# A change to a kernel

A Trainium2 kernel in raw Bass. Each change is traced through the code before it is run; then its result is given, and at the end why.

## The inputs

From the reference program:

~~~python
kernel_name = 'mk_prb_d1_jaxref_r8_406f87'
_drawn_inputs = setup_inputs
def setup_inputs(seed: int=0):
    np.random.seed(seed)
    _w = jnp.asarray
    def _L0_attn_setup():
        import jax, jax.numpy as jnp
        import numpy as np
        D_MODEL = 128
        H = 16
        BZ = 64
        key = jax.random.key(seed)
        ks = jax.random.split(key, 9)
        B, N = (4, 512)
        s = 1.0 / np.sqrt(D_MODEL)
        x = jax.random.normal(ks[0], (B, N, D_MODEL), jnp.float32)
        Wq = jax.random.normal(ks[1], (D_MODEL, D_MODEL), jnp.float32) * s
        Wk = jax.random.normal(ks[2], (D_MODEL, D_MODEL), jnp.float32) * s
        Wv = jax.random.normal(ks[3], (D_MODEL, D_MODEL), jnp.float32) * s
        Wo = jax.random.normal(ks[4], (D_MODEL, D_MODEL), jnp.float32) * s
        bq = jax.random.normal(ks[5], (D_MODEL,), jnp.float32) * 0.01
        bk = jax.random.normal(ks[6], (D_MODEL,), jnp.float32) * 0.01
        bv = jax.random.normal(ks[7], (D_MODEL,), jnp.float32) * 0.01
        bo = jax.random.normal(ks[8], (D_MODEL,), jnp.float32) * 0.01
        return {'x': x, 'Wq': Wq, 'bq': bq, 'Wk': Wk, 'bk': bk, 'Wv': Wv, 'bv': bv, 'Wo': Wo, 'bo': bo}
    _L0_attn_in = _L0_attn_setup()
    def _L0_ffn_setup():
        import jax, jax.numpy as jnp
        import numpy as np
        BS, L, D = (4, 256, 128)
        H, E, K = (8, 16, 2)
        HD = D // H
        I = 512 // H
        key = jax.random.key(seed)
        ks = jax.random.split(key, 10)
        s = lambda k, shp, fan: jax.random.normal(k, shp, jnp.float32) / np.sqrt(fan)
        return {'x': jax.random.normal(ks[0], (BS, L, D), jnp.float32), 'Wm': s(ks[1], (D, D), D), 'bm': jnp.zeros((D,), jnp.float32), 'expert_emb': jax.random.normal(ks[2], (HD, E), jnp.float32), 'W1': s(ks[3], (E, HD, I), HD), 'b1': jnp.zeros((E, I), jnp.float32), 'W2': s(ks[4], (E, I, HD), I), 'b2': jnp.zeros((E, HD), jnp.float32), 'Wo': s(ks[5], (D, D), D), 'bo': jnp.zeros((D,), jnp.float32)}
    _L0_ffn_in = _L0_ffn_setup()
    _d = {'L0_attn_x': _L0_attn_in['x'], 'L0_attn_Wq': _L0_attn_in['Wq'], 'L0_attn_bq': _L0_attn_in['bq'], 'L0_attn_Wk': _L0_attn_in['Wk'], 'L0_attn_bk': _L0_attn_in['bk'], 'L0_attn_Wv': _L0_attn_in['Wv'], 'L0_attn_bv': _L0_attn_in['bv'], 'L0_attn_Wo': _L0_attn_in['Wo'], 'L0_attn_bo': _L0_attn_in['bo'], 'L0_ffn_Wm': _L0_ffn_in['Wm'], 'L0_ffn_bm': _L0_ffn_in['bm'], 'L0_ffn_expert_emb': _L0_ffn_in['expert_emb'], 'L0_ffn_W1': _L0_ffn_in['W1'], 'L0_ffn_b1': _L0_ffn_in['b1'], 'L0_ffn_W2': _L0_ffn_in['W2'], 'L0_ffn_b2': _L0_ffn_in['b2'], 'L0_ffn_Wo': _L0_ffn_in['Wo'], 'L0_ffn_bo': _L0_ffn_in['bo']}
    _x0 = _d['L0_attn_x']
    _d['L0_attn_x'] = jax.random.normal(jax.random.fold_in(jax.random.key(seed), 1), (16, 512, 128), dtype=_x0.dtype)
    del _x0
    return _d
def setup_inputs(seed=0):
    import zlib
    import numpy as np
    out = dict(_drawn_inputs(seed))
    spreads = {'L0_ffn_bm': (0.0, 0.1),
     'L0_ffn_b1': (0.0, 0.1),
     'L0_ffn_b2': (0.0, 0.1),
     'L0_ffn_bo': (0.0, 0.1)}
    factors = {'L0_attn_bq': 38.231, 'L0_attn_bk': 64.0, 'L0_attn_bv': 5.843, 'L0_attn_bo': 6.164}
    for name, (base, spread) in spreads.items():
        noise = np.random.default_rng([zlib.crc32(name.encode()), seed]).standard_normal(out[name].shape)
        drawn = base * np.exp(spread * noise) if base else spread * noise
        out[name] = jnp.asarray(drawn.astype(out[name].dtype))
    for name, factor in factors.items():
        out[name] = (out[name] * factor).astype(out[name].dtype)
    return out
~~~

## The kernel

This version passes the check below. Parts that the changes do not touch are left out, as marked.

~~~python
from contextlib import ExitStack
import concourse.bass as bass
from concourse import mybir
F32 = mybir.dt.float32
BF16 = mybir.dt.bfloat16
U32 = mybir.dt.uint32
ALU = mybir.AluOpType
ACT = mybir.ActivationFunctionType
AX = mybir.AxisListType
B, N, D = 16, 512, 128
P = 128
NT = N // P
AH, AD = 16, 8
NG = AH // 2
BZ = 64
NBK = N // BZ
FH, FD = 8, 16
NE, HID = 16, 64
NTILE = NE * HID // P
# ... lines 20 to 26 stand in the diff
FFN_ROWS = len(TERMS) * FD
GATE_ROWS = 3 * NE
BIG = 3.0e38
HEAD_ORDER = [0, 2, 4, 6, 1, 3, 5, 7]
GROUPS = FH * NTILE // 2
# ... lines 32 to 34 left out
PAIR_WIDTH = sum(UNIT_WIDTH)
# ... lines 36 to 40 left out
def key_range(i):
    if i == 0:
        return 0, N
# ... lines 44 to 55 stand in the diff
class Count:
    def __init__(self):
        self.base, self.n = 0, 0
    def up(self, k=1):
        self.n += k
        return self.base + self.n
    @property
    def now(self):
        return self.base + self.n
# ... lines 65 to 79 stand in the diff
def program(nc, x, wq, bq, wk, bk, wv, bv, wo_a, wm, bm, emb, w1b1, w2, b2, wo_f, bo_a, bo_f,
            ident_d, gate_spread_d, head_sum_d, den_spread_d, rank_d, minus_d, out):
    with ExitStack() as ctx:
# ... lines 83 to 86 left out
        def sem(name):
            return ctx.enter_context(nc.semaphore(name))
        wq_sb, wk_sb, wv_sb, wm_sb, wof_sb = (sb(n, [P, D]) for n in ("wq", "wk", "wv", "wm", "wof"))
# ... lines 90 to 125 left out
        q_parts, k_parts, t_parts, g_parts = (sb(n, [P, 3, N], BF16) for n in
                                              ("q_parts", "k_parts", "t_parts", "g_parts"))
# ... lines 128 to 133 left out
        q_st = sb("q_st", [P, NG, N], BF16)
        k_st = sb("k_st", [P, 2, NG, N], BF16)
        k_dg = sb("k_dg", [P, NG, 2 * N], BF16)
        v_dg = sb("v_dg", [P, NBK, NG, 32])
# ... lines 138 to 148 left out
        u_bank, g_bank, s_bank, c_bank = (ps(n, [P, N]) for n in ("u_bank", "g_bank", "s_bank", "c_bank"))
        const_in = sem("const_in")
        made = sem("made")
        w1_split = sem("w1_split")
        w1_in = sem("w1_in")
        x_in, xr_in = sem("x_in"), sem("xr_in")
# ... lines 155 to 161 stand in the diff
        ring_full, ring_free = sem("ring_full"), sem("ring_free")
        u_full, u_free = sem("u_full"), sem("u_free")
        g_full, g_free = sem("g_full"), sem("g_free")
        s_full, s_free = sem("s_full"), sem("s_free")
        c_full, c_free = sem("c_full"), sem("c_free")
        hid_ready, gated_ready, prob_ready = sem("hid_ready"), sem("gated_ready"), sem("prob_ready")
        comb_ready, o_ready, on_ready = sem("comb_ready"), sem("o_ready"), sem("on_ready")
        k_turn, kd_in, halves_added = sem("k_turn"), sem("kd_in"), sem("halves_added")
        xb_ready, y_out = sem("xb_ready"), sem("y_out")
        dve_done, act_done, pool_done = sem("dve_done"), sem("act_done"), sem("pool_done")
        x_rows = x.rearrange("(b t p) d -> b p t d", p=P, t=NT)
        out_rows = out.rearrange("(b t p) d -> b p t d", p=P, t=NT)
        loads = [
            (wm_sb[:, :], wm), (ident[:, :], ident_d), (wq_sb[:, :], wq), (wk_sb[:, :], wk),
# ... lines 176 to 186 left out
        def _(sp):
            x_used, xr_used, c_seen, ring_seen = Count(), Count(), Count(), Count()
            q_s, k_s, t_s, g_s, m_s = Count(), Count(), Count(), Count(), Count()
            counts = [x_used, xr_used, c_seen, ring_seen, q_s, k_s, t_s, g_s, m_s]
            def load_x(b):
# ... lines 192 to 221 stand in the diff
                        r = HALF * ab + AD * s
                        sp.dma_start(k_dg[r:r + AD, :, N * ab:N * (ab + 1)],
                                     k_turned[HALF * ab:HALF * (ab + 1), part, :]).then_inc(kd_in, 16)
            def place_max():
                for h in range(2):
                    sp.wait_ge(m_split, m_s.up())
                    for ab in range(2):
                        for part in range(3):
                            r = HALF * ab + QK_ROWS + part
                            sp.dma_start(q_st[r:r + 1, 4 * h:4 * h + 4, :],
                                         m_parts[:, h, part, HALF * ab:HALF * (ab + 1)]).then_inc(m_in, 16)
                ring_seen.up(GROUPS + 2 * NG)
            def store(b):
                sp.wait_ge(c_free, c_seen.up(OUT_C))
                sp.dma_start(out_rows[b], y[:, :, :]).then_inc(y_out, 16)
            def prologue():
                load_x(0)
                for dst, src in loads:
                    sp.dma_start(dst, src).then_inc(const_in, 16)
                sp.wait_ge(made, N_MADE)
                for ab in range(2):
                    r = HALF * ab + QK_ROWS
                    sp.dma_start(k_dg[r:r + 3, :, N * ab:N * (ab + 1)], minus_d).then_inc(w1_in, 16)
                sp.wait_ge(w1_split, 1)
                for s, (_, part) in enumerate(TERMS):
                    sp.dma_start(w1_st[FD * s:FD * (s + 1), :], w1parts[0:FD, part, :]).then_inc(w1_in, 16)
# ... lines 248 to 279 stand in the diff
            def power():
                pool.wait_ge(var_ready, var_s.up())
                nc.gpsimd.tensor_tensor(rstd[:, :], var_eps[:, :], minus_half[:, :], ALU.pow).then_inc(rstd_ready, 1)
            zeros = zero_col[:, :].broadcast_to([P, N])
            def split(src, parts, done):
                link(nc.gpsimd.tensor_tensor(parts[:, 0, :], src, zeros, ALU.add))
                link(nc.gpsimd.tensor_tensor(qk_tmp[:, :], src, parts[:, 0, :], ALU.subtract))
# ... lines 287 to 313 stand in the diff
                nc.gpsimd.memset(q_st[:, :, :].bitcast(U32), 0).then_inc(made, 1)
                nc.gpsimd.memset(k_st[:, :, :, :].bitcast(U32), 0).then_inc(made, 1)
                nc.gpsimd.memset(k_dg[:, :, :].bitcast(U32), 0).then_inc(made, 1)
                pool.wait_ge(const_in, 16 * len(loads))
                pool.wait_ge(made, N_MADE)
# ... lines 319 to 341 stand in the diff
            ring_s, l2_s, g_s, s_s, c_s, o1_s = (Count() for _ in range(6))
            counts = [ring_s, l2_s, g_s, s_s, c_s, o1_s]
            def take_xnT():
                act.wait_ge(s_full, s_s.up())
                nc.scalar.activation(xnT[:, :], s_bank[:, :], ACT.Identity).then_inc(s_free, 1)
            def gate_exp():
                act.wait_ge(s_free, s_s.up())
# ... lines 349 to 355 stand in the diff
                act.wait_ge(c_full, c_s.up())
                nc.scalar.activation(k32[:, :], c_bank[:, :], ACT.Identity, bias=bias3[:, 1:2]).then_inc(c_free, 1)
            def copy_gates(n):
                act.wait_ge(g_full, g_s.up())
# ... lines 360 to 366 stand in the diff
                        if gi >= G_RING and gi % 2 == 0:
# ... lines 368 to 389 stand in the diff
                        at = n * UNIT_WIDTH[0]
# ... lines 391 to 410 stand in the diff
            step = Count()
            x_s, r_s, sf, cf, uf, gf, pz_s = (Count() for _ in range(7))
            m_s, t_s, g_s, t_in_s, g_in_s, m_in_s, xb_s, y_s, comb_s, v_s, o_s = (Count() for _ in range(11))
            counts = [step, x_s, r_s, sf, cf, uf, gf, pz_s, m_s, t_s, g_s, t_in_s, g_in_s, m_in_s, xb_s, y_s,
                      comb_s, v_s, o_s]
            def link(ins):
                ins.then_inc(dve_done, 1)
                dve.wait_ge(dve_done, step.up())
# ... lines 419 to 423 left out
            def norm_stats():
                dve.wait_ge(x_in, x_s.up(16))
                for j in range(NT):
                    ins = nc.vector.bn_stats(stats[:, j, :], xt[:, j, :])
                link(ins)
                nc.vector.tensor_copy(idle[:, :], bias3[:, 0:1])
                for j in range(NT):
                    ins = nc.vector.bn_aggr(mean_var[:, j, :], stats[:, j, :])
                link(ins)
                nc.vector.tensor_scalar(var_eps[:, :], mean_var[:, :, 1], EPS, None, ALU.add).then_inc(var_ready, 1)
            def normalise():
                dve.wait_ge(rstd_ready, r_s.up())
                for j in range(NT):
                    ins = nc.vector.tensor_scalar(xn[:, j, :], xt[:, j, :], mean_var[:, j, 0:1], rstd[:, j:j + 1],
                                                  ALU.subtract, ALU.mult)
                ins.then_inc(xn_ready, 1)
# ... lines 440 to 445 stand in the diff
                split(t32[:, :], t_parts, dve_tmp[:, :], t_split)
                dve.wait_ge(t_split, t_s.up())
            R = NT * FH // 4
            def by_expert(t):
                return t[:, :].rearrange("p (r e h) -> p r h e", r=R, h=4)
# ... lines 451 to 461 stand in the diff
                        link(nc.vector.scalar_tensor_tensor(c1[:, :], z[:, :], 0.0, rank[:, :], ALU.is_equal, ALU.mult))
                    else:
                        link(nc.vector.scalar_tensor_tensor(z2[:, :], one1[:, :], -BIG, z[:, :], ALU.mult, ALU.add))
                        link(nc.vector.tensor_reduce(per_head(1, False), by_expert(z2), AX.X, ALU.max))
                        link(nc.vector.tensor_tensor(by_expert(one2), by_expert(z2), per_head(1), ALU.is_equal))
                        link(nc.vector.tensor_tensor(c1[:, :], one2[:, :], rank[:, :], ALU.mult))
                    link(nc.vector.tensor_reduce(per_head(2 + n, False), by_expert(c1), AX.X, ALU.max))
                    link(nc.vector.tensor_tensor(by_expert(one), by_expert(c1), per_head(2 + n), ALU.is_equal))
                link(nc.vector.tensor_tensor(c1[:, :], one1[:, :], one2[:, :], ALU.add))
                dve.wait_ge(pz_ready, pz_s.up())
                link(nc.vector.tensor_reduce(per_head(4, False), by_expert(pz), AX.X, ALU.add))
                link(nc.vector.reciprocal(top[:, 5, :], top[:, 4, :]))
                link(nc.vector.tensor_tensor(z2[:, :], pz[:, :], c1[:, :], ALU.mult))
                nc.vector.tensor_tensor(by_expert(c1), by_expert(z2), per_head(5), ALU.mult).then_inc(gate_ready, 1)
            def take_gates():
                dve.wait_ge(s_full, sf.up())
                nc.vector.tensor_copy(gT32[:, :], s_bank[:, :]).then_inc(s_free, 1)
                dve.wait_ge(s_free, sf.now)
                wait(dve, g_in, g_in_s.now)
                g_in_s.up(16 * 6)
                split(gT32[:, :], g_parts, dve_tmp[:, :], g_split)
                dve.wait_ge(g_split, g_s.up())
            def take_v():
                dve.wait_ge(s_full, sf.up())
                for m in range(NBK):
                    for ab in range(2):
                        rows = slice(HALF * ab, HALF * (ab + 1))
                        src = s_bank[rows, m * HALF:(m + 1) * HALF].rearrange("p (g d) -> p g d", d=AD)
                        bias = bv_sb[rows, HALF * ab:HALF * (ab + 1)].rearrange("p (g d) -> p g d", d=AD)
                        ins = nc.vector.tensor_tensor(v_dg[rows, m, :, 16 * ab:16 * ab + AD], src, bias, ALU.add)
                ins.then_inc(s_free, 1)
            def take_max(g, c):
                bank, full, free, cnt = ((s_bank, s_full, s_free, sf), (c_bank, c_full, c_free, cf))[c % 2]
# ... lines 495 to 501 left out
            def take_mT(h):
                rows = slice(0, MXR)
                dve.wait_ge(s_full, sf.up())
                nc.vector.tensor_copy(mT32[:, :], s_bank[rows, 0:P]).then_inc(s_free, 1)
                dve.wait_ge(s_free, sf.now)
                wait(dve, m_in, m_in_s.now)
                m_in_s.up(16 * 6)
                split(mT32[:, :], m_parts[:, h, :, :], m_tmp[:, :], m_split)
                dve.wait_ge(m_split, m_s.up())
# ... lines 511 to 514 left out
            def take_comb():
                dve.wait_ge(c_full, cf.up())
                nc.vector.tensor_copy(combT[:, :], c_bank[:, :]).then_inc(c_free, 1)
            def take_o(grp):
                bank, full, free = ((u_bank, u_full, u_free), (g_bank, g_full, g_free))[grp]
                dve.wait_ge(full, uf.up() if grp == 0 else gf.now)
                nc.vector.tensor_copy(o_sb[:, grp, :], bank[:, :]).then_inc(free, 1)
            def normalise_o(grp):
                bank, full, free, cnt = ((c_bank, c_full, c_free, cf), (s_bank, s_full, s_free, sf))[grp]
                dve.wait_ge(full, cnt.up())
                nc.vector.reciprocal(rden[:, grp, :], bank[:, :]).then_inc(free, 1)
                dve.wait_ge(free, cnt.now)
                nc.vector.tensor_tensor(o_sb[:, grp, :], o_sb[:, grp, :], rden[:, grp, :], ALU.mult).then_inc(on_ready, 1)
            def finish():
                dve.wait_ge(xb_ready, xb_s.up())
                wait(dve, y_out, y_s.now)
                y_s.up(16)
# ... lines 532 to 538 stand in the diff
                        normalise_o(0)
                    if gi == 4:
                        if with_out:
                            take_o(1)
                        take_v()
                        if with_out:
# ... lines 545 to 550 stand in the diff
                    if gi >= LAG and (gi - LAG) % 2 == 0:
                        gate_half(half)
                        half += 1
                    for chunk in rest:
# ... lines 555 to 560 stand in the diff
                nc.vector.memset(v_dg[:, :, :, :], 0.0).then_inc(made, 1)
                nc.vector.memset(mx[0][:, :], 0.0)
                nc.vector.memset(mx[1][:, :], 0.0)
                dve.wait_ge(made, N_MADE)
                for ab in range(2):
                    rows = slice(HALF * ab, HALF * (ab + 1))
                    ins = nc.vector.memset(v_dg[rows, :, :, 16 * ab + AD:16 * ab + AD + 1], 1.0)
                link(ins)
                dve.wait_ge(const_in, 16 * len(loads))
                norm_stats()
                split(w1raw, w1parts, w1tmp, w1_split)
# ... lines 572 to 598 stand in the diff
                    normalise_o(0)
                    normalise_o(1)
                    finish()
            over_batches(dve, counts, prologue, body)
# ... lines 603 to 612 stand in the diff
            def turn_xn():
                pe.wait_ge(xn_ready, xn_s.up())
                claim(s_free, s_uses)
# ... lines 616 to 629 stand in the diff
                ins.then_inc(s_full, 1)
            def turn_gates():
                pe.wait_ge(gate_ready, gate_s.up())
                claim(s_free, s_uses)
# ... lines 634 to 636 left out
            def values():
                claim(s_free, s_uses)
                for m in range(NBK):
                    for ab in range(2):
                        ins = mm(s_bank[HALF * ab:HALF * (ab + 1), m * HALF:(m + 1) * HALF],
                                 xnT[:, m * BZ:(m + 1) * BZ], wv_sb[:, HALF * ab:HALF * (ab + 1)], start=True, stop=True)
                ins.then_inc(s_full, 1)
            def score_chunk(g, c):
                bank, full, free, uses = ((s_bank, s_full, s_free, s_uses), (c_bank, c_full, c_free, c_uses))[c % 2]
                claim(free, uses)
                for i, col in CHUNKS[c]:
                    lo, hi = key_range(i)
                    for ab in range(2):
                        ins = mm(bank[HALF * ab:HALF * (ab + 1), col:col + hi - lo],
                                 q_st[:, g, i * BZ:(i + 1) * BZ], k_st[:, ab, g, lo:hi], start=True, stop=True)
                ins.then_inc(full, 1)
            def turn_max(h):
                pe.wait_ge(c_free, c_uses.now)
                claim(s_free, s_uses)
                nc.tensor.transpose(s_bank[:, 0:P], mx[h][:, :], ident[:, :]).then_inc(s_full, 1)
            def hidden(gi):
                h = HEAD_ORDER[gi // 4]
                for a in range(2):
                    t = 2 * (gi % 4) + a
                    ins = mm(ring[:, gi % 2, a, :], w1_st[:, t * P:(t + 1) * P], t_st[:, h, :], start=True, stop=True)
                ins.then_inc(ring_full, 1)
            def second(n):
                h, u = HEAD_ORDER[n // 2], n % 2
                claim(g_free, g_uses)
                mm(g_bank[:, :], gate_spread[0:HALF + GATE_ROWS, 2 * (h % 2) + u, :], g_st[0:HALF + GATE_ROWS, h // 2, :],
                   start=True, stop=True).then_inc(g_full, 1)
                claim(u_free, u_uses)
                pe.wait_ge(hid_ready, hid_s.now + 2 * (n + 1))
# ... lines 670 to 674 left out
            def combine():
                pe.wait_ge(halves_added, added_s.up(FH))
                claim(c_free, c_uses)
                mm(c_bank[:, :], b2_sb[:, :], gT32[:, :], start=True, stop=False, skip_group_check=True)
                for group in range(2):
                    for q in range(4):
                        ins = mm(c_bank[32 * q:32 * (q + 1), :], head_sum[:, group, :], gated[:, 8 * group + 2 * q, :],
                                 start=False, stop=(group == 1), skip_group_check=True)
                ins.then_inc(c_full, 1)
# ... lines 684 to 691 left out
            def attend(grp, ms):
# ... lines 693 to 695 left out
                for m in ms:
                    for lo, width in query_runs(m):
                        n = next(k for k in range(2) if m in [a for a, _ in UNITS[k]])
# ... lines 699 to 706 left out
            def spread_den(grp):
                bank, full, free, uses = ((c_bank, c_full, c_free, c_uses), (s_bank, s_full, s_free, s_uses))[grp]
                claim(free, uses)
                pe.wait_ge((u_free, g_free)[grp], (u_uses, g_uses)[grp].now)
                mm(bank[:, :], den_spread[:, :], o_sb[:, grp, :], start=True, stop=True).then_inc(full, 1)
            def project_out():
                claim(c_free, c_uses)
                pe.wait_ge(on_ready, on_s.up(2))
                for j in range(NT):
                    tok = slice(j * P, (j + 1) * P)
                    mm(c_bank[:, tok], combT[:, tok], wof_sb[:, :], start=True, stop=False)
# ... lines 718 to 724 stand in the diff
                        if gi == 0:
                            pe.wait_ge(t_in, t_in_s.up(16 * len(TERMS)))
                        if gi < 2:
                            if with_out:
                                pe.wait_ge(prob_ready, prob_s.now + gi - 1)
                        else:
                            pe.wait_ge(hid_ready, hid_s.now + gi - 1)
                        hidden(gi)
                    if with_out:
                        if gi < 4:
                            attend(1, [2 * gi, 2 * gi + 1])
                            if gi == 0:
                                spread_den(0)
                        if gi == OUT_AT:
                            project_out()
                    if gi == 4:
                        values()
                        if with_out:
                            spread_den(1)
# ... lines 744 to 750 stand in the diff
                    if gi >= LAG and (gi - LAG) % 2 == 0:
                        second(half)
                        half += 1
                    for chunk in rest:
# ... lines 755 to 760 stand in the diff
                pe.wait_ge(made, N_MADE)
                turn_xn()
# ... lines 763 to 774 stand in the diff
                    for n in range(2):
                        if g == 0:
                            pe.wait_ge(hid_ready, hid_s.now + n - 1)
# ... lines 778 to 796 stand in the diff
                        attend(0, [2 * (g - 4), 2 * (g - 4) + 1])
# ... lines 798 to 804 stand in the diff
                    spread_den(0)
                    spread_den(1)
                    project_out()
            over_batches(pe, counts, prologue, body)
def kernel(**inputs):
# ... lines 810 to 816 left out
    def pair_cols(w):
        return w.reshape(-1, NG, 2, AD).transpose(0, 2, 3, 1).reshape(-1, D)
    wv = a["L0_attn_Wv"].reshape(D, NG, 2, AD).transpose(0, 2, 1, 3).reshape(D, D)
    bv = a["L0_attn_bv"].reshape(NG, 2, AD).transpose(1, 0, 2).reshape(1, D)
    wo_a = _np.zeros((4, 2, 16, 2, D), f32)
    wo_a[:, :, :AD] = a["L0_attn_Wo"].reshape(2, 4, 2, AD, D).transpose(1, 2, 3, 0, 4)
# ... lines 823 to 826 left out
    for hp in range(FH // 2):
        for ab in range(2):
            emb[:, hp, ab, ab, :, hp] = a["L0_ffn_expert_emb"]
            b2[ab, :, hp, hp, ab, :] = a["L0_ffn_b2"]
# ... lines 831 to 835 left out
    gate_spread = _np.zeros((2, HALF, 2, 2, NE // 2, FD), _ml.bfloat16)
    for ab in range(2):
        for part in range(3):
            for e in range(NE):
                gate_spread[ab, NE * part + e, ab, e // 8, e % 8, :] = 1
    head_sum = _np.zeros((NE // 2, FD, 2, 2, FD), f32)
    for o in range(FD):
        for ab in range(2):
            head_sum[:, o, ab, ab, o] = 1
    den_spread = _np.zeros((8, 16, 8, 16), f32)
    for k in range(8):
        den_spread[k, AD, k, :] = 1
    arrays = {
        "x": a["L0_attn_x"].reshape(B * N, D),
# ... lines 850 to 857 left out
        "minus": _np.full((3, NG * N), -1, _ml.bfloat16),
# ... lines 859 to 865 left out
    args.append(nc.dram_tensor("out_0", (B * N, D), _mybir.dt.from_np(_np.dtype("float32")), kind="ExternalOutput").ap())
    program(nc, *args)
    r = _run(nc, [feed], core_ids=[0])
    return r.results[0]["out_0"].reshape(B, N, D)
~~~

## The check

Each version is built for the chip and then run in the instruction-level simulator with its race detector on. The run must end, and the outputs must be finite and agree with the reference within bounds. A version can fail by a data race, a semaphore race, a deadlock, NaN or inf, wrong values, a read of memory that it has not written, or a refusal by the build. The simulator fills memory that was never written with NaN and refuses most reads of bytes that still belong to an earlier tile.

## Change 1, to the kernel above

~~~diff
--- before.py
+++ after.py
@@ -20,7 +20,7 @@
 EPS = 1e-5
 SCALE = float(AD) ** -0.5
 TERMS = [(0, 0), (0, 1), (0, 2), (1, 0), (1, 1), (2, 0)]
-QK_DMAS = 4 * len(TERMS)
+HEAD_DMAS = 2 * len(TERMS)
 MXR = NG * NBK // 2
 QK_ROWS = len(TERMS) * AD
 HALF = 64
@@ -44,12 +44,15 @@
     return BZ * (i - 1), BZ * min(i + 2, NBK)
 CHUNKS = [[(0, 0)], [(1, 0), (2, 192), (7, 384)], [(3, 0), (4, 192)], [(5, 0), (6, 192)]]
 REDUCES = [[(0, 0, 1, 512)], [(1, 0, 2, 192), (7, 384, 1, 128)], [(3, 0, 2, 192)], [(5, 0, 2, 192)]]
-FIRST_CHUNK = 8
-MAX_AT = (21, GROUPS + 1)
+FIRST_CHUNK = 6
+MAX_AT = (19, GROUPS - 1)
 LAG = 5
 OUT_AT = 8
-PREP_S, PREP_C, OUT_S, OUT_C = 3, 3, 1, 2
-GELU_S, GELU_C, SUM_C = 2 * NG + 3, 2 * NG, 1
+STATS_AT, NORM_AT = 12, 17
+TURN_AT = GROUPS - 2
+T_AT, Q_AT, K_AT = GROUPS, GROUPS + 2, GROUPS + 3
+OUT_S, CHUNK_S, GATES_S = 1, 2 * NG + 2, 1
+OUT_C, CHUNK_C, SUM_C = 2, 2 * NG, 1
 def chunks_at(gi):
     here = [k for k in range(4 * NG) if FIRST_CHUNK + 3 * k // 4 == gi]
     return here[:1], here[1:]
@@ -65,15 +68,16 @@
 def over_batches(eng, counts, prologue, body):
     prologue()
     before = [c.n for c in counts]
-    body(0, True)
+    body(0, True, True)
     per = [c.n - k for c, k in zip(counts, before)]
-    with eng.Fori(1, B - 1, 1) as b:
+    with eng.Fori(1, B - 2, 1) as b:
         for c, k, p in zip(counts, before, per):
             c.base, c.n = b * p + k, 0
-        body(b, True)
+        body(b, True, True)
     for c, k, p in zip(counts, before, per):
-        c.base, c.n = (B - 1) * p + k, 0
-    body(B - 1, False)
+        c.base, c.n = (B - 2) * p + k, 0
+    body(B - 2, True, False)
+    body(B - 1, False, False)
 def wait(eng, sem, value):
     if not (isinstance(value, int) and value <= 0):
         eng.wait_ge(sem, value)
@@ -155,7 +159,7 @@
         var_ready, rstd_ready, xn_ready = sem("var_ready"), sem("rstd_ready"), sem("xn_ready")
         q_split, k_split = sem("q_split"), sem("k_split")
         t_split, g_split, m_split = sem("t_split"), sem("g_split"), sem("m_split")
-        t_in, g_in, qk_in, m_in = sem("t_in"), sem("g_in"), sem("qk_in"), sem("m_in")
+        t_in, g_in, q_in, k_in, m_in = (sem(n) for n in ("t_in", "g_in", "q_in", "k_in", "m_in"))
         pz_ready = sem("pz_ready")
         gate_ready = sem("gate_ready")
         v_ready = sem("v_ready")
@@ -192,30 +196,32 @@
                 wait(sp, xn_ready, x_used.now)
                 x_used.up()
                 sp.dma_start(xt[:, :, :], x_rows[b]).then_inc(x_in, 16)
-            def restack_ffn():
+            def restack_t():
                 sp.wait_ge(t_split, t_s.up())
                 for s, (part, _) in enumerate(TERMS):
                     sp.dma_start(t_st[FD * s:FD * (s + 1), :, :], t_parts[:, part, :]).then_inc(t_in, 16)
+            def restack_k():
+                sp.wait_ge(k_split, k_s.up())
+                for ab in range(2):
+                    for s, (_, part) in enumerate(TERMS):
+                        r = HALF * ab + AD * s
+                        sp.dma_start(k_st[r:r + AD, ab, :, :],
+                                     k_parts[HALF * ab:HALF * (ab + 1), part, :]).then_inc(k_in, 16)
+            def restack_g():
                 sp.wait_ge(g_split, g_s.up())
                 for ab in range(2):
                     for part in range(3):
                         r = HALF * ab + NE * part
                         sp.dma_start(g_st[r:r + NE, :, :],
                                      g_parts[HALF * ab:HALF * (ab + 1), part, :]).then_inc(g_in, 16)
-            def restack_qk():
+            def restack_q():
                 wait(sp, ring_full, ring_seen.now)
                 sp.wait_ge(q_split, q_s.up())
                 for ab in range(2):
                     for s, (part, _) in enumerate(TERMS):
                         r = HALF * ab + AD * s
                         sp.dma_start(q_st[r:r + AD, :, :],
-                                     q_parts[HALF * ab:HALF * (ab + 1), part, :]).then_inc(qk_in, 16)
-                sp.wait_ge(k_split, k_s.up())
-                for ab in range(2):
-                    for s, (_, part) in enumerate(TERMS):
-                        r = HALF * ab + AD * s
-                        sp.dma_start(k_st[r:r + AD, ab, :, :],
-                                     k_parts[HALF * ab:HALF * (ab + 1), part, :]).then_inc(qk_in, 16)
+                                     q_parts[HALF * ab:HALF * (ab + 1), part, :]).then_inc(q_in, 16)
                 sp.wait_ge(k_turn, k_s.now)
                 for ab in range(2):
                     for s, (_, part) in enumerate(TERMS):
@@ -248,32 +254,36 @@
                 for part in range(3):
                     r = FFN_ROWS + part
                     sp.dma_start(w1_st[r:r + 1, :], w1parts[FD:FD + 1, part, :]).then_inc(w1_in, 16)
-                restack_ffn()
-                restack_qk()
+                load_x(1)
+                restack_t()
+                restack_k()
+                restack_g()
+                restack_q()
                 place_max()
-                c_seen.up(PREP_C + GELU_C)
-            def body(b, more):
-                if more:
-                    load_x(b + 1)
+                c_seen.up(3 + CHUNK_C + 3)
+            def body(b, more, more2):
+                if more2:
+                    load_x(b + 2)
                 wait(sp, xb_ready, xr_used.now)
                 xr_used.up()
                 sp.dma_start(xr[:, :, :], x_rows[b]).then_inc(xr_in, 16)
+                if more:
+                    restack_t()
+                    restack_k()
+                    restack_g()
+                    restack_q()
                 c_seen.up(SUM_C)
-                if more:
-                    restack_ffn()
-                    restack_qk()
-                    c_seen.up(PREP_C)
                 store(b)
                 if more:
                     place_max()
-                    c_seen.up(GELU_C)
+                    c_seen.up(CHUNK_C + (3 if more2 else 0))
             over_batches(sp, counts, prologue, body)
             sp.wait_ge(y_out, 16 * B)
         @block.gpsimd
         def _(pool):
             step = Count()
-            var_s, q_s, k_s, xr_s, q_in_s, c_s, kd_in_s, u_s = (Count() for _ in range(8))
-            counts = [step, var_s, q_s, k_s, xr_s, q_in_s, c_s, kd_in_s, u_s]
+            var_s, q_s, k_s, xr_s, q_in_s, k_in_s, c_s, kd_in_s, u_s = (Count() for _ in range(9))
+            counts = [step, var_s, q_s, k_s, xr_s, q_in_s, k_in_s, c_s, kd_in_s, u_s]
             def link(ins):
                 ins.then_inc(pool_done, 1)
                 pool.wait_ge(pool_done, step.up())
@@ -287,27 +297,32 @@
                 link(nc.gpsimd.tensor_tensor(parts[:, 1, :], qk_tmp[:, :], zeros, ALU.add))
                 nc.gpsimd.tensor_tensor(parts[:, 2, :], qk_tmp[:, :], parts[:, 1, :], ALU.subtract).then_inc(done, 1)
             def split_qk():
-                wait(pool, qk_in, q_in_s.now)
-                q_in_s.up(QK_DMAS * 16)
-                pool.wait_ge(c_free, c_s.up(2))
+                wait(pool, q_in, q_in_s.now)
+                q_in_s.up(HEAD_DMAS * 16)
+                pool.wait_ge(c_free, c_s.up())
                 split(q32[:, :], q_parts, q_split)
                 pool.wait_ge(q_split, q_s.up())
+                wait(pool, k_in, k_in_s.now)
+                k_in_s.up(HEAD_DMAS * 16)
                 pool.wait_ge(c_free, c_s.up())
                 split(k32[:, :], k_parts, k_split)
                 pool.wait_ge(k_split, k_s.up())
                 wait(pool, kd_in, kd_in_s.now)
-                kd_in_s.up(16 * 2 * len(TERMS))
+                kd_in_s.up(HEAD_DMAS * 16)
                 for part in range(3):
                     ins = nc.gpsimd.tensor_tensor(
                         k_turned[:, part, :].rearrange("p (k m) -> p m k", m=NBK),
                         k_parts[:, part, :].rearrange("p (m k) -> p m k", m=NBK),
                         zero_col[:, :].unsqueeze(2).broadcast_to([P, NBK, BZ]), ALU.add)
                 ins.then_inc(k_turn, 1)
-            def add_halves():
+            def gelu_phase(early):
                 for j in range(FH):
                     pool.wait_ge(u_free, u_s.up(2))
                     nc.gpsimd.tensor_tensor(gated[:, 2 * j, :], gated[:, 2 * j, :], gated[:, 2 * j + 1, :],
                                             ALU.add).then_inc(halves_added, 1)
+                    if early and j == 1:
+                        power()
+                c_s.up(CHUNK_C + (1 if early else 0))
             def prologue():
                 nc.gpsimd.memset(zero_col[:, :], 0.0).then_inc(made, 1)
                 nc.gpsimd.memset(minus_half[:, :], -0.5).then_inc(made, 1)
@@ -319,23 +334,20 @@
                 nc.gpsimd.tensor_tensor(bo_sb[:, :], bo_two[:, 0, :], bo_two[:, 1, :], ALU.add).then_inc(made, 1)
                 pool.wait_ge(made, N_MADE + 1)
                 power()
+                c_s.up()
                 split_qk()
-                c_s.up(GELU_C)
-                add_halves()
-            def body(b, more):
-                if more:
-                    power()
+                gelu_phase(True)
+            def body(b, more, more2):
                 pool.wait_ge(xr_in, xr_s.up(16))
                 pool.wait_ge(c_free, c_s.now)
                 for j in range(NT):
                     ins = nc.gpsimd.tensor_tensor(xb[:, j, :], xr[:, j, :], bo_sb[:, :], ALU.add)
                 ins.then_inc(xb_ready, 1)
-                c_s.up(SUM_C)
                 if more:
                     split_qk()
-                    c_s.up(OUT_C + GELU_C)
+                    c_s.up(SUM_C + OUT_C)
                     u_s.up()
-                    add_halves()
+                    gelu_phase(more2)
             over_batches(pool, counts, prologue, body)
         @block.scalar
         def _(act):
@@ -349,7 +361,7 @@
                 nc.scalar.activation(pz[:, :], z[:, :], ACT.Exp).then_inc(pz_ready, 1)
                 s_s.up()
             def take_q():
-                act.wait_ge(c_full, c_s.up(2))
+                act.wait_ge(c_full, c_s.up())
                 nc.scalar.activation(q32[:, :], c_bank[:, :], ACT.Identity, bias=bq_scaled[:, :],
                                      scale=SCALE).then_inc(c_free, 1)
             def take_k():
@@ -360,7 +372,9 @@
                 if n >= 2:
                     act.wait_ge(u_free, l2_s.now + n - 1)
                 nc.scalar.activation(gates[:, n % 2, :], g_bank[:, :], ACT.Identity).then_inc(g_free, 1)
-            def gelu_phase():
+            def gelu_phase(early):
+                s_s.up(CHUNK_S)
+                c_s.up(CHUNK_C)
                 for gi in range(GROUPS + LAG):
                     if gi < GROUPS:
                         act.wait_ge(ring_full, ring_s.up())
@@ -368,22 +382,29 @@
                             act.wait_ge(u_full, l2_s.now + (gi - G_RING) // 2 + 1)
                         nc.scalar.activation(hid[:, gi % G_RING, :, :], ring[:, gi % 2, :, :],
                                              ACT.Gelu).then_inc(hid_ready, 1)
+                    if early and gi == TURN_AT:
+                        take_xnT()
                     if gi >= LAG and (gi - LAG) % 2 == 0:
                         copy_gates((gi - LAG) // 2)
+                    if early and gi == Q_AT:
+                        c_s.up()
+                        take_q()
+                    if early and gi == K_AT:
+                        take_k()
                 l2_s.up(2 * FH)
-                s_s.up(GELU_S)
-                c_s.up(GELU_C)
+                s_s.up()
             def prologue():
                 act.wait_ge(const_in, 16 * len(loads))
                 nc.scalar.mul(bq_scaled[:, :], bias3[:, 0:1], SCALE).then_inc(act_done, 1)
                 act.wait_ge(act_done, 1)
                 take_xnT()
                 gate_exp()
+                s_s.up(GATES_S)
+                c_s.up()
                 take_q()
                 take_k()
-                gelu_phase()
-            def body(b, more):
-                c_s.up(SUM_C)
+                gelu_phase(True)
+            def body(b, more, more2):
                 for g in range(NG):
                     for n in range(2):
                         act.wait_ge(ring_full, ring_s.up())
@@ -391,20 +412,15 @@
                         src = ring[:, n, :, :].rearrange("p a n -> p (a n)")[:, 0:UNIT_WIDTH[n]]
                         nc.scalar.activation(prob_half[g // 4][:, g % 4, at:at + UNIT_WIDTH[n]], src,
                                              ACT.Exp).then_inc(prob_ready, 1)
-                    if more and g == 0:
-                        take_xnT()
-                    if more and g == 4:
-                        take_q()
-                    if more and g == 5:
+                    if more and g == 1:
                         gate_exp()
-                    if more and g == 6:
-                        take_k()
+                c_s.up(SUM_C)
                 if more:
-                    s_s.up(OUT_S)
+                    s_s.up(GATES_S + OUT_S)
                     c_s.up(OUT_C)
                     l2_s.up()
                     g_s.up()
-                    gelu_phase()
+                    gelu_phase(more2)
             over_batches(act, counts, prologue, body)
         @block.vector
         def _(dve):
@@ -440,6 +456,7 @@
             def take_t():
                 dve.wait_ge(c_full, cf.up())
                 nc.vector.tensor_scalar(t32[:, :], c_bank[:, :], bias3[:, 2:3], None, ALU.add).then_inc(c_free, 1)
+            def split_t():
                 dve.wait_ge(c_free, cf.now)
                 wait(dve, t_in, t_in_s.now)
                 t_in_s.up(16 * len(TERMS))
@@ -451,11 +468,12 @@
             def per_head(k, spread=True):
                 v = top[:, k, :].rearrange("p (r h) -> p r h", h=4)
                 return v.unsqueeze(3).broadcast_to([P, R, 4, NE]) if spread else v
-            def route():
+            def take_logits():
                 dve.wait_ge(s_full, sf.up())
                 zp = s_bank[:, :].rearrange("p (r e h) -> p r h e", r=R, h=4)
                 link(nc.vector.tensor_reduce(per_head(0, False), zp, AX.X, ALU.max))
                 nc.vector.tensor_tensor(by_expert(z), zp, per_head(0), ALU.subtract).then_inc(s_free, 1)
+            def route():
                 dve.wait_ge(s_free, sf.now)
                 for n, (zz, one) in enumerate([(z, one1), (z2, one2)]):
                     if n == 0:
@@ -532,7 +550,7 @@
                 dve.wait_ge(c_full, cf.up())
                 nc.vector.tensor_tensor(y[:, :, :].rearrange("p t d -> p (t d)"), c_bank[:, :],
                                         xb[:, :, :].rearrange("p t d -> p (t d)"), ALU.add).then_inc(c_free, 1)
-            def gelu_phase(with_out):
+            def gelu_phase(with_out, early):
                 half = 0
                 for gi in range(GROUPS + LAG):
                     if with_out and gi == 0:
@@ -545,6 +563,12 @@
                             normalise_o(1)
                     if with_out and gi == OUT_AT:
                         finish()
+                    if early and gi == STATS_AT:
+                        norm_stats()
+                    if early and gi == NORM_AT:
+                        normalise()
+                    if early and gi == TURN_AT:
+                        sf.up()
                     first, rest = chunks_at(gi)
                     for chunk in first:
                         take_max(chunk // 4, chunk % 4)
@@ -555,6 +579,10 @@
                         take_max(chunk // 4, chunk % 4)
                     if gi in MAX_AT:
                         take_mT(MAX_AT.index(gi))
+                    if early and gi == T_AT:
+                        take_t()
+                if early:
+                    take_logits()
             def prologue():
                 nc.vector.memset(t_st[:, :, :], 1.0).then_inc(made, 1)
                 nc.vector.memset(g_st[:, :, :].bitcast(U32), 0).then_inc(made, 1)
@@ -572,27 +600,23 @@
                 normalise()
                 sf.up()
                 take_t()
+                split_t()
+                take_logits()
                 route()
-                cf.up()
                 take_gates()
-                cf.up()
-                gelu_phase(False)
-            def body(b, more):
+                cf.up(2)
+                gelu_phase(False, True)
+            def body(b, more, more2):
                 if more:
-                    norm_stats()
-                    normalise()
+                    split_t()
+                    route()
+                    cf.up(2)
                 take_comb()
-                if more:
-                    sf.up()
-                    take_t()
-                    route()
-                    cf.up()
                 take_o(0)
                 if more:
                     take_gates()
-                    cf.up()
                     gf.up()
-                    gelu_phase(True)
+                    gelu_phase(True, more2)
                 else:
                     gf.up()
                     take_o(1)
@@ -603,10 +627,11 @@
         @block.tensor
         def _(pe):
             mm = nc.tensor.matmul
+            xnT_at, t_at = [None], [None]
             xn_s, s_uses, c_uses, u_uses, g_uses, ring_uses = (Count() for _ in range(6))
-            gate_s, hid_s, prob_s, added_s, t_in_s, g_in_s, qk_s, m_s, kd_s, on_s = (Count() for _ in range(10))
+            gate_s, hid_s, prob_s, added_s, t_in_s, g_in_s, q_s, k_s, m_s, kd_s, on_s = (Count() for _ in range(11))
             counts = [xn_s, s_uses, c_uses, u_uses, g_uses, ring_uses, gate_s, hid_s, prob_s, added_s, t_in_s, g_in_s,
-                      qk_s, m_s, kd_s, on_s]
+                      q_s, k_s, m_s, kd_s, on_s]
             def claim(free, uses):
                 wait(pe, free, uses.now)
                 uses.up()
@@ -616,14 +641,16 @@
                 for j in range(NT):
                     ins = nc.tensor.transpose(s_bank[:, j * P:(j + 1) * P], xn[:, j, :], ident[:, :])
                 ins.then_inc(s_full, 1)
+                xnT_at[0] = s_uses.now
+            def project_t():
+                pe.wait_ge(s_free, xnT_at[0])
+                project(wm_sb, c_bank, c_free, c_uses, c_full)
+                t_at[0] = c_uses.now
             def project(weight, bank, free, uses, full):
                 claim(free, uses)
                 mm(bank[:, :], weight[:, :], xnT[:, :], start=True, stop=True).then_inc(full, 1)
-            def project_t():
-                wait(pe, s_free, s_uses.now)
-                project(wm_sb, c_bank, c_free, c_uses, c_full)
             def logits():
-                pe.wait_ge(c_free, c_uses.now)
+                pe.wait_ge(c_free, t_at[0])
                 claim(s_free, s_uses)
                 for j in range(NT):
                     ins = mm(s_bank[:, j * P:(j + 1) * P], t32[:, j * P:(j + 1) * P], emb_sb[:, :], start=True, stop=True)
@@ -718,7 +745,7 @@
                     for grp in range(2):
                         ins = mm(c_bank[:, tok], o_sb[:, grp, tok], woa_sb[:, grp, :], start=False, stop=(grp == 1))
                 ins.then_inc(c_full, 1)
-            def gelu_phase(with_out):
+            def gelu_phase(with_out, early):
                 half = 0
                 for gi in range(GROUPS + LAG):
                     if gi < GROUPS:
@@ -744,7 +771,10 @@
                     if gi == LAG:
                         pe.wait_ge(g_in, g_in_s.up(16 * 6))
                     if gi == FIRST_CHUNK:
-                        pe.wait_ge(qk_in, qk_s.up(16 * QK_DMAS))
+                        pe.wait_ge(k_in, k_s.up(16 * HEAD_DMAS))
+                        pe.wait_ge(q_in, q_s.up(16 * HEAD_DMAS))
+                    if early and gi == TURN_AT:
+                        turn_xn()
                     first, rest = chunks_at(gi)
                     for chunk in first:
                         score_chunk(chunk // 4, chunk % 4)
@@ -755,6 +785,14 @@
                         score_chunk(chunk // 4, chunk % 4)
                     if gi in MAX_AT:
                         turn_max(MAX_AT.index(gi))
+                    if early and gi == T_AT:
+                        project_t()
+                    if early and gi == Q_AT:
+                        project(wq_sb, c_bank, c_free, c_uses, c_full)
+                    if early and gi == K_AT:
+                        project(wk_sb, c_bank, c_free, c_uses, c_full)
+                if early:
+                    logits()
                 hid_s.up(GROUPS)
             def prologue():
                 pe.wait_ge(const_in, 16 * len(loads))
@@ -763,12 +801,12 @@
                 project_t()
                 logits()
                 project(wq_sb, c_bank, c_free, c_uses, c_full)
+                project(wk_sb, c_bank, c_free, c_uses, c_full)
                 turn_gates()
-                project(wk_sb, c_bank, c_free, c_uses, c_full)
                 pe.wait_ge(w1_in, 16 * 11)
-                gelu_phase(False)
-            def body(b, more):
-                pe.wait_ge(kd_in, kd_s.up(16 * 2 * len(TERMS)))
+                gelu_phase(False, True)
+            def body(b, more, more2):
+                pe.wait_ge(kd_in, kd_s.up(16 * HEAD_DMAS))
                 for g in range(NG):
                     if g % 4 == 0:
                         pe.wait_ge(m_in, m_s.up(16 * 6))
@@ -778,19 +816,8 @@
                         else:
                             pe.wait_ge(prob_ready, prob_s.now + 2 * g + n - 1)
                         shifted(g, n)
-                    if g == 0:
+                    if g == 1:
                         combine()
-                    if more:
-                        if g == 0:
-                            turn_xn()
-                        if g == 1:
-                            project_t()
-                        if g == 2:
-                            logits()
-                        if g == 3:
-                            project(wq_sb, c_bank, c_free, c_uses, c_full)
-                        if g == 5:
-                            project(wk_sb, c_bank, c_free, c_uses, c_full)
                     if g >= 4:
                         if g == 4:
                             pe.wait_ge(prob_ready, prob_s.now + 8)
@@ -798,7 +825,7 @@
                 prob_s.up(2 * NG)
                 if more:
                     turn_gates()
-                    gelu_phase(True)
+                    gelu_phase(True, more2)
                 else:
                     pe.wait_ge(prob_ready, prob_s.now)
                     attend(1, range(NBK))
~~~

### Trace

1. Diff hunks in order.
- Constants: `HEAD_DMAS` = 12 replaces `QK_DMAS`. `FIRST_CHUNK` = 6 and `MAX_AT` = (19, 31), with GROUPS = 8*8//2 = 32. `STATS_AT` = 12, `NORM_AT` = 17, `TURN_AT` = 30, `T_AT` = 32, `Q_AT` = 34, `K_AT` = 35. `CHUNK_S` = 18, `GATES_S` = 1, `OUT_S` = 1, `CHUNK_C` = 16, `OUT_C` = 2, `SUM_C` = 1.
- `over_batches`: body takes (b, more, more2), and the last two batches are peeled.
- Semaphores: `qk_in` is split into `q_in` and `k_in`.
- SP: separate restack functions in order t, k, g, q, and x loaded two batches ahead.
- Pool: `split_qk` uses two input semaphores, and `power()` moves inside `gelu_phase`.
- Scalar: `take_xnT`, `take_q` and `take_k` move into `gelu_phase`, with new `s_s` and `c_s` skips.
- Vector: `split_t` and `take_logits` are cut out; norm work and `take_t` move into the phase.
- PE: `turn_xn`, the three projections and `logits` move into the phase. `xnT_at` and `t_at` are remembered. `combine` moves to g == 1.

2. Constants and schedule. Chunk k is met at gi = 6 + 3k//4. Chunk 0 is at 6, chunk 15 at 17, chunk 16 at 18, chunk 31 at 29. `turn_max(0)` at 19 follows chunk 15, and `turn_max(1)` at 31 follows chunk 31. `turn_xn` at gi 30 therefore falls after every chunk but before `turn_max(1)`. The loop reaches gi = 36, so T_AT, Q_AT and K_AT are all reached.

3. Prologue, c_bank. PE issues t (use 1), q (2), k (3). DVE `take_t` takes 1. Scalar does `c_s.up()` = 1, then `take_q` waits `c_full` 2 and `take_k` waits 3. Pool does `c_s.up()` = 1, then waits `c_free` 2 and 3. DVE adds `cf.up(2)` = 3. All agree.

4. Prologue, s_bank. PE: `turn_xn` is use 1, `logits` use 2, `turn_gates` use 3. Scalar `take_xnT` waits `s_full` 1 and increments `s_free`. DVE `sf.up()` = 1, `take_logits` waits 2, `take_gates` waits 3. Scalar `gate_exp` waits `s_free` at `s_s.up()` = 2. These three uses proceed.

5. What does the scalar counter hold after `gate_exp`? The context of its hunk shows `nc.scalar.activation(pz[:, :], z[:, :], ACT.Exp).then_inc(pz_ready, 1)` followed by `s_s.up()` and then `def take_q():`. Old line 348 is the wait and 349 and 350 are these two, so nothing lies unseen between them. The trailing `s_s.up()` belongs to `gate_exp` and sets the count to 3, which already stands for `turn_gates`. The new prologue then runs `s_s.up(GATES_S)`, making 4. Is `turn_gates` counted twice?

6. The old totals settle what the trailing up meant. Old body: xnT 1, `gate_exp` 2, `OUT_S` 1, `GELU_S` 19, total 23. Old PE body: `turn_xn`, `logits`, `turn_gates`, `spread_den(1)`, `values`, 16 chunks, 2 `turn_max`, total 23. So the inner up was the gates use, and it is unchanged in the new version.

7. New first `gelu_phase(False, True)` on PE, counting s_bank. It starts at 3 uses. `values` at gi 4 is use 4, since its call stands under `if gi == 4` without a `with_out` test. Chunks with c % 2 == 0 number two per g, so 16 uses: 5 to 20. `turn_max(0)` is among them in order at gi 19, giving 21 uses by the end of gi 29. `turn_xn` at gi 30 is use 22, with `xnT_at` = 22. `turn_max(1)` at gi 31 is use 23, and `logits` use 24.

8. Same phase on scalar: `s_s` is 4 on entry, `s_s.up(CHUNK_S)` gives 22, and at gi == TURN_AT `take_xnT` waits `act.wait_ge(s_full, s_s.up())` = 23. The intended value was 22: 3 + 18 + 1.

9. Can 23 be reached? The 23rd `s_full` increment comes from `turn_max(1)`. That calls `claim(s_free, s_uses)`, which waits `s_free` >= 22. The 22nd `s_free` increment is the one `take_xnT` posts after reading the `turn_xn` output. DVE only skips that use, by `if early and gi == TURN_AT: sf.up()`, and posts nothing for it. Its next use is `take_mT(1)`, which needs `s_full` 23. Scalar waits for PE, PE for scalar, and DVE for PE.

10. Could an unseen line supply one more increment? `take_max` has lines left out, but its releases balanced the old claims and are not changed. `s_full` rises once per PE use, and the printed uses give 22 before `turn_max(1)`. The batch total confirms the slip: new scalar body 1 + 1 + 2 + 18 + 1 + 1 = 24, against PE 1 + 1 + 1 + 16 + 1 + 1 + 1 + 1 = 23.

11. Does PE reach gi 30 without another fault? `norm_stats` at gi 12 needs x of batch 1. `load_x(1)` stands in the SP prologue before `restack_t`, waits for the first `xn_ready` (posted after the reads of `xt`), and so loads safely. `turn_xn` of batch 0 is long finished before `normalise` at gi 17: `take_t`, which DVE has passed, needs `xnT`. So `xn` is free to overwrite.

12. Pool `power()` after j == 1 waits `u_free` 4, which `second(3)` at gi 11 supports. `var_ready` comes at gi 12, and DVE waits `rstd_ready` only at gi 17. Pool's j == 1 has no need of gi 17, so there is no cycle. PE's gi 30 `turn_xn` waits `xn_ready` 2, posted at gi 17.

13. Restacking order. SP waits `k_split` before `g_split`. `k_split` needs q and k projected, which PE now issues before `turn_gates`, so `restack_g` is reached. At gi 5 PE waits `g_in` 96, and at gi 6 `k_in` and `q_in` 192 each; all are issued in the SP prologue. `place_max` follows `kd_in` work. No earlier stop appears.

14. Races before the stop: `t32` is rewritten only by the early `take_t` at gi 32, never reached. `xnT` would be rewritten by `take_xnT` after `values` has read it, and this write is not reached either. `rstd` and `mean_var` are rewritten after `normalise` of batch 0 has completed through `xn_ready` and the chain behind it.

15. Weighing. The double count of the gates use makes `take_xnT` wait for `s_full` 23 while its own release gates that increment. It depends on no timing and arises in the prologue's phase, before any output is stored. Nothing seen fails before it, so the forecast is a hang of scalar, PE and vector at gi 30 and 31.

Verdict before the run: it deadlocks (chance of passing: 3 in 100).

### Result

The version deadlocked.

~~~text
DeadlockException: Deadlock detected!
simulate(): machine quiescent with 11 timeline(s) still parked — deadlock:
  Core 0: ACT waits for PE, PE waits for ACT.
  The program has branches, so an instruction said to be still to come may never run.
  Core 0: ACT is stuck at I-795 (Activation, kernel.py:358): s_full (Sem128) is 22 and must be >= 23. PE I-3148 (Matmult, kernel.py:683) would add 1, but PE is stuck at it; 69 more instructions would add to it.
  Core 0: PE is stuck at I-3148 (Matmult, kernel.py:683): s_free (Sem129) is 21 and must be >= 22. ACT I-795 (Activation, kernel.py:358) would add 1, but ACT is stuck at it; 70 more instructions would add to it.
  Core 0: DVE is stuck at I-1724 (EventSemaphore, just before kernel.py:532): g_free (Sem127) is 13 and must be >= 14. ACT I-800 (Activation, kernel.py:374) would add 1, but comes 3 instructions after I-795, where ACT is stuck; 54 more instructions would add to it.
  Core 0: SP is stuck at I-150 (DMACopy, kernel.py:237): m_split (Sem113) is 1 and must be >= 2. DVE I-1736 (TensorTens
~~~

## Trying a fix

Steps 5 to 9 found the deadlock: `gate_exp` already counts `turn_gates`, so `GATES_S` counts it again and ACT asks for `s_full` 23 while PE needs `s_free` 22. Another miscount of intervening uses remains: with `FIRST_CHUNK` 6, chunk 1 takes `c_bank` before `project_out`, so `store` needs 26, not 25.

~~~diff
--- before.py
+++ after.py
@@ -238,6 +238,6 @@
                                          m_parts[:, h, part, HALF * ab:HALF * (ab + 1)]).then_inc(m_in, 16)
                 ring_seen.up(GROUPS + 2 * NG)
-            def store(b):
-                sp.wait_ge(c_free, c_seen.up(OUT_C))
+            def store(b, more):
+                sp.wait_ge(c_free, c_seen.up(OUT_C) + (1 if more else 0))
                 sp.dma_start(out_rows[b], y[:, :, :]).then_inc(y_out, 16)
             def prologue():
@@ -274,5 +274,5 @@
                     restack_q()
                 c_seen.up(SUM_C)
-                store(b)
+                store(b, more)
                 if more:
                     place_max()
@@ -360,5 +360,4 @@
                 act.wait_ge(s_free, s_s.up())
                 nc.scalar.activation(pz[:, :], z[:, :], ACT.Exp).then_inc(pz_ready, 1)
-                s_s.up()
             def take_q():
                 act.wait_ge(c_full, c_s.up())
~~~

ACT now enters the first phase at 3, waits for `s_full` 22, and totals 23 per batch like PE. `store` waits for 26 when chunk 1 precedes `finish`, and for 25 in the last batch, while `c_seen` still advances by 22. The longer store wait closes no cycle, because `place_max` is needed only after gi 19. Left-out lines and aliases in the moved stages are the remaining risk; the printed counts agree. Chance of passing: 85 in 100.

The patched version passed the check.

The run confirms that both mends together pass; the patched version was not run on a chip. Neither mend was tested alone, so the early store is shown by the count, not by a run. The try's 26 and 25 are counts for batch 0. With `more`, batch b waits for 26 + 22b, and the last batch waits for 352. `c_seen` advances by 22, and ACT's count by 23, only in batches 0 to 13. In batch 14 `c_seen` advances by 19, and in the last batch by 3. The patch cures the deadlock and adds only the order that `store` needs. It gives up no part of the change. Dropping `GATES_S` from both ACT calls would be another place to mend.

## Why change 1 failed

The rule comes from the code: each `s_bank` use adds one to `s_full` and one to `s_free`, so an engine that waits on them must count each use once. Before the change `gate_exp` alone counted `turn_gates`. The store was protected because chunks began at gi 8, after `project_out` in the same step, so `OUT_C` = 2 reached its use.

A chip would hang too, since by the code each wait needs an increment that the other engine withholds.

The trace in hindsight. The forecast was right. Steps 5, 7 and 8 hold, and so does the wait between ACT and PE in step 9; the message bears out their count.

Step 9 is false in "and DVE for PE": DVE is stuck on `g_free` >= 14, which ACT I-800 would raise. That is the release of the 14th gates use, met at gi 31 ahead of `take_mT(1)`.

The trace never recounted `c_seen` in `store`, though `FIRST_CHUNK` fell below `OUT_AT`. By the count that early store is a second fault in the failing version, hidden by the deadlock; the patched version adds 1 to the wait where `more` holds. Step 10 leaned on left-out lines of `take_max`; the reported 22 and 21 settle that doubt.

To carry over. When uses of a shared bank are moved between phases and the skip counts are renamed, sum each engine's counter per batch against the producer's uses, including ups left inside unchanged helpers. Where uses change order, recount also every wait that stands between them.
